# A change to a kernel

A Trainium2 kernel in raw Bass. Each change is traced through the code before it is run; then its result is given, and at the end why.

## The inputs

The reference program's inputs, by name, type and shape:

~~~text
x: float32 [64, 256, 256]
ctx_768: float32 [64, 77, 192]
L0_xattn_Wq: float32 [256, 512]
L0_xattn_Wk: float32 [192, 512]
L0_xattn_Wv: float32 [192, 512]
L0_xattn_Wo: float32 [512, 256]
L0_xattn_bo: float32 [256]
L0_ffn_sim_matrix: float32 [256, 16]
L0_ffn_gates: float32 [16]
L0_ffn_q_proj: float32 [16, 256, 64]
L0_ffn_k_proj: float32 [16, 256, 64]
L0_ffn_v_proj: float32 [16, 256, 64]
L0_ffn_o_proj: float32 [16, 64, 256]
~~~

## The kernel

This version passes the check below. Parts that the changes do not touch are left out, as marked.

~~~python
import concourse.bass as bass
from concourse import mybir
from concourse.alu_op_type import AluOpType as ALU
from contextlib import ExitStack
F32 = mybir.dt.float32
F32R = mybir.dt.float32r
U32 = mybir.dt.uint32
ACT = mybir.ActivationFunctionType
AX = mybir.AxisListType
def xattn_moe_kernel(nc, x, ctx_in, Wq, Wk, Wv, Wo, bo, sim_matrix, gates, q_proj, k_proj, v_proj, o_proj, out, rw_dram):
    B, T, C = x.shape
    NC, DC = ctx_in.shape[1:]
    P = 128
    NT = T // P
    CC = C // P
    INNER = Wq.shape[1]
    D = 64
    H = INNER // D
    HC = INNER // P
    GB = 3
    GROUPS = (B + GB - 1) // GB
    KEYS = GB * NC
    KP = KEYS + KEYS % 2
    TK = KP // 2
# ... lines 25 to 27 left out
    E = sim_matrix.shape[1]
    QKV = 3 * D
    EP = E // 2
# ... lines 31 to 33 left out
    SCALE = D ** -0.5
    MASKED = -1e30
    BIG = 3e38
# ... lines 37 to 48 left out
    assert len(A_ORDER) % A_BANKS == 0
    B_XT, B_QKV = 0, 2
    B_FILLS, B_BANKS = B_QKV + NT * EP, 3
    C_QK, C_S, C_PT, C_PV = 0, 1, 2, 3
    assert B_FILLS % B_BANKS == 0
    HB = H // 2
    def b_at(n, fill):
        return B_FILLS * n + fill + 1
# ... lines 57 to 63 stand in the diff
        return per_batch * n + which + 1
    def on(n):
        return 0 <= n < B
    def job(i, slot):
# ... lines 68 to 75 left out
    with es:
        def sb(name, shape, dt=F32):
            return es.enter_context(nc.sbuf_tensor(name, shape, dt))
        def split(name, shape):
            return sb(name + "_hi", shape, F32R), sb(name + "_lo", shape, F32R)
        def sem(name):
            return es.enter_context(nc.semaphore(name))
# ... lines 83 to 90 left out
        sig = sb("sig", [P, E])
# ... lines 92 to 94 left out
        iota = sb("iota", [P, E])
        xt = sb("xt", [P, NT, C])
        xb = sb("xb", [P, NT, C])
        probs = sb("probs", [P, NT, HN])
        xn = probs[:, :, :].rearrange("p t c -> p (t c)")[:, 0:NT * C].rearrange("p (t c) -> p t c", t=NT)
        x2_first = sb("x2_first", [P, NT, C])
        late_tiles = sb("late_tiles", [P, 2 * NT * C + T])
        x2_tiles = [x2_first, *[late_tiles[:, k * NT * C:(k + 1) * NT * C].rearrange("p (t c) -> p t c", t=NT) for k in range(2)]]
        aT2 = late_tiles[:, 2 * NT * C:]
        stats = [sb(f"stats{k}", [P, NT, 6]) for k in (1, 2)]
        mv = [sb(f"mv{k}", [P, NT, 2]) for k in (1, 2)]
# ... lines 106 to 111 stand in the diff
        both = sb("both", [P, 2, 2, KP], F32R)
        only = sb("only", [P, 2, 2, KP], F32R)
        draft = sb("draft", [P, 2, 4 * C], F32R)
        gq = sb("gq", [P, HC, CC, 2, 2 * NC], F32R)
# ... lines 116 to 122 left out
        rw_all = sb("rw_all", [P, EP, T])
        z = sb("z", [P, NT, E])
# ... lines 125 to 136 left out
        rw = sb("rw", [P, NT, E])
        acc = sb("acc", [P, NT, 2, QKV])
# ... lines 139 to 146 left out
        x2n = mix[:, 2:2 + NT, :]
# ... lines 148 to 159 left out
        def bank_b(fill):
            return banks_b[fill % B_BANKS]
# ... lines 162 to 164 left out
        xt_fill, xt_hi, xt_evac = sem("xt_fill"), sem("xt_hi"), sem("xt_evac")
        s_fill = sem("s_fill")
        pt_fill, pt_hi, pt_evac = sem("pt_fill"), sem("pt_hi"), sem("pt_evac")
        y_fill, y_evac = sem("y_fill"), sem("y_evac")
        ct_fill, ct_hi, ct_evac = sem("ct_fill"), sem("ct_hi"), sem("ct_evac")
        kv_fill, kv_hi, kv_evac = sem("kv_fill"), sem("kv_hi"), sem("kv_evac")
        g_fill, g_hi, g_evac = sem("g_fill"), sem("g_hi"), sem("g_evac")
        u_fill, u_hi, u_evac = sem("u_fill"), sem("u_hi"), sem("u_evac")
        g_in, u_in = sem("g_in"), sem("u_in")
        draft_out = [sem(f"draft_out{k}") for k in range(2)]
        wq_fill, wq_hi = sem("wq_fill"), sem("wq_hi")
        b_fill, b_hi, b_evac = sem("b_fill"), sem("b_hi"), sem("b_evac")
        rT_fill, y2_fill, y2_evac = sem("rT_fill"), sem("y2_fill"), sem("y2_evac")
        c_fill, c_hi, c_evac = sem("c_fill"), sem("c_hi"), sem("c_evac")
        x_in, ct_in, y_out = sem("x_in"), sem("ct_in"), sem("y_out")
        ln_stats = [sem(f"ln_stats{k}") for k in (1, 2)]
        ln_var = [sem(f"ln_var{k}") for k in (1, 2)]
        ln_pow = [sem(f"ln_pow{k}") for k in (1, 2)]
        ln_done = [sem(f"ln_done{k}") for k in (1, 2)]
        rn_step = sem("rn_step")
        xb_ready = sem("xb_ready")
        s_max_ready, p_exp, p_sum_ready, p_ready = sem("s_max_ready"), sem("p_exp"), sem("p_sum_ready"), sem("p_ready")
        top_ready, idx_ready = sem("top_ready"), sem("idx_ready")
        pool_step = sem("pool_step")
        g_ready, e_ready, w_ready, w_sum_ready = sem("g_ready"), sem("e_ready"), sem("w_ready"), sem("w_sum_ready")
        rw_ready, qkv_ready, v2_ready = sem("rw_ready"), sem("qkv_ready"), sem("v2_ready")
        rwT_ready, rwT_out, rw_all_in, aT2_ready = sem("rwT_ready"), sem("rwT_out"), sem("rw_all_in"), sem("aT2_ready")
        p2_exp, p2_sum_ready, p2_ready = sem("p2_exp"), sem("p2_sum_ready"), sem("p2_ready")
        mix_ready, mix_hi, mix_lo = sem("mix_ready"), sem("mix_hi"), sem("mix_lo")
# ... lines 194 to 199 stand in the diff
        sim_raw, sim_sq = [setup[:, P + k * CC * E:P + (k + 1) * CC * E].rearrange("p (a b) -> p a b", a=CC) for k in range(2)]
        sim_n, half_e, iota_i = [setup[:, P + (2 * CC + k) * E:P + (2 * CC + k + 1) * E] for k in range(3)]
        iota_i = iota_i.bitcast(mybir.dt.int32)
        g_dram = nc.dram_tensor("g_dram", (GROUPS, GB, P, HC * CC * 2 * 2 * NC), F32, kind="Internal").ap()
# ... lines 204 to 206 left out
        SP_COLS = EP * T // 2
        stage = [*[mix[:, k * EP // 2:(k + 1) * EP // 2, :].rearrange("p a b -> p (a b)") for k in range(2)],
                 late_tiles[:, 0:SP_COLS]]
        SLOTS = len(stage)
        E4 = E // 4
        def proj_piece(cc, quarter):
# ... lines 213 to 216 left out
            hi, lo = [t[:, cc, E + e0 * QKV:E + e1 * QKV] for t in wqkv]
# ... lines 218 to 228 left out
        def chunked_piece(dst, src, n):
            cols = n * src.shape[2]
            hi, lo = [t.rearrange("p a b -> p (a b)") for t in dst]
            return ([(lambda s: s[:, 0:cols].rearrange("p (a b) -> p a b", a=n), src)], hi,
                    [(lo, hi, slice(0, P), slice(0, cols))])
        def context_piece(dst, src):
            hi, lo = dst
            return ([(lambda s: s[:, 0:INNER], src[0:P, :]), (lambda s: s[0:D, INNER:2 * INNER], src[P:DC, :]),
                     (lambda s: s[D:P, INNER:2 * INNER], src[P:DC, :])], hi[:, :, :].rearrange("p a b -> p (a b)"),
                    [(lo[:, :], hi[:, 0, :], slice(0, P), slice(0, INNER)),
                     (hi[D:P, 1, :], hi[D:P, 1, :], slice(D, P), slice(INNER, 2 * INNER))])
        wo2_rows = o_proj.rearrange("(a e) d b -> (e d) a b", e=2)
        PIECES = [
# ... lines 242 to 246 left out
            *[chunked_piece([t[:, k * EP // 2:(k + 1) * EP // 2, :] for t in wo2],
                            wo2_rows[:, k * EP // 2:(k + 1) * EP // 2, :], EP // 2) for k in range(2)],
        ]
        W_K, W_Q, W_V, W_O, W_QKV, W_O2 = 0, 2, 3, 5, (7, 9, 11, 13), 15
        assert len(PIECES) == W_O2 + 1 and all(piece[1] is None or piece[1].shape[1] <= SP_COLS for piece in PIECES)
# ... lines 252 to 258 stand in the diff
            def load_x(n):
                if n:
                    sp.wait_ge(xb_ready, at(1, n - 1, 0))
                    sp.wait_ge(ln_done[0], at(NT, n - 1, NT - 1))
                sp.dma_start(xt[:, :, :], x[n, :, :].rearrange("(t p) c -> p t c", p=P)).then_inc(x_in, 16)
# ... lines 264 to 279 left out
            def store_u(gm, f):
                hc, slot = f // 2, f % 2
# ... lines 282 to 287 left out
            def load_g(n):
                gm, b = n // GB, n % GB
                for k in range(2):
                    sp.wait_ge(draft_out[k], stored(gm) + 16 * (H // 2))
                if n:
                    sp.wait_ge(s_fill, at(2 * NT, n - 1, 3))
                sp.dma_start(gq[:, :, :, :, :].rearrange("p a b c d -> p (a b c d)").bitcast(F32), g_dram[gm, b, :, :]).then_inc(g_in, 16)
            def load_u(n):
                gm, b = n // GB, n % GB
                for k in range(2):
                    sp.wait_ge(draft_out[k], stored(gm + 1))
                if n:
                    sp.wait_ge(y_fill, at(1, n - 1, 0))
                full = (PC - 1) * P
                sp.dma_start(uo[:, 0:PC - 1, :, :].rearrange("p a b c -> p a (b c)").bitcast(F32),
                             u_dram[gm, b, 0:full, :].rearrange("(a p) x -> p a x", p=P)).then_inc(u_in, 16)
                sp.dma_start(uo[0:REST, PC - 1, :, :].rearrange("p b c -> p (b c)").bitcast(F32),
                             u_dram[gm, b, full:HN, :]).then_inc(u_in, 16)
# ... lines 306 to 312 left out
            def load_weights(pieces):
                for k in pieces:
                    if k >= SLOTS:
                        sp.wait_ge(wt_ready, k - SLOTS + 1)
                    for view, src in PIECES[k][0]:
                        sp.dma_start(view(stage[k % SLOTS]), src).then_inc(wt_in[k % SLOTS], 16)
            load_weights(range(0, 1))
            load_x(0)
            load_weights(range(1, 4))
            load_ctx(1)
            load_weights(range(4, 6))
            def step(i):
                def turn(slot):
                    if job(i, slot):
# ... lines 327 to 329 left out
                        elif kind == "u":
                            store_u(gm, f)
                if i % 3 == 2 and i // 3 + 3 < GROUPS:
                    load_ctx(i // 3 + 3)
# ... lines 334 to 343 stand in the diff
                turn("E2")
                turn("E3")
                turn("M1")
                turn("M2")
                turn("M3")
                if i % 3 != 1 and on(i + 2):
                    load_u(i + 2)
                turn("L1")
                turn("L2")
            for hc, pieces in enumerate(((6,), (7, 8), (9,), (10, 11))):
# ... lines 354 to 363 stand in the diff
        @block.tensor
        def _(pe):
            def product(dst, lhs, rhs, start=True, stop=True):
                nc.tensor.matmul(dst, lhs[1], rhs[0], start=start, stop=False)
                nc.tensor.matmul(dst, lhs[0], rhs[1], start=False, stop=False)
                return nc.tensor.matmul(dst, lhs[0], rhs[0], start=False, stop=stop)
            def part(pair, *at_):
                return [t[at_] for t in pair]
            def freed(slot, i):
                for back in range(A_BANKS, 3 * len(A_ORDER), A_BANKS):
                    place = A_ORDER.index(slot) - back
                    held, at_step = A_ORDER[place % len(A_ORDER)], i + place // len(A_ORDER)
                    if held[:2] == "PT":
                        if on(at_step + 1):
# ... lines 378 to 387 left out
                    elif job(at_step, held):
                        return taken(*job(at_step, held))
                last = [opening for opening in OPENING if bank_job(0, *opening) is bank_a(slot)][-1]
                return taken(0, *last)
            def taken(gm, kind, f):
                if kind == "ct":
                    pe.wait_ge(ct_evac, at(1, gm, 0))
                elif kind == "k":
                    pe.wait_ge(kv_evac, at(H, gm, f))
                elif kind == "v":
                    pe.wait_ge(kv_evac, at(H, gm, HC + f))
                elif kind == "g":
                    pe.wait_ge(g_evac, at(H, gm, f))
                else:
# ... lines 402 to 408 stand in the diff
            def weights(n, piece):
                if n == 0:
                    pe.wait_ge(wt_ready, piece + 1)
            def a_xT(n):
                pe.wait_ge(ln_done[0], at(NT, n, NT - 1))
                for cc in range(CC):
                    for t in range(NT):
                        last = nc.tensor.transpose(bank_a("XT")[:, cc * T + t * P:cc * T + (t + 1) * P],
                                                   xn[:, t, cc * P:(cc + 1) * P], ident[:, :])
                last.then_inc(xt_fill, 1)
# ... lines 419 to 433 left out
            def j_k(gm, hc):
# ... lines 435 to 437 left out
                context_product(bank_job(gm, "k", hc)[:, keys], wk, slice(hc * P, (hc + 1) * P), keys).then_inc(kv_fill, 1)
            def j_v(gm, hc):
                weights(gm, W_V)
                keys = slice(0, KP)
                context_product(bank_job(gm, "v", hc)[:, keys], wv, slice(hc * P, (hc + 1) * P), keys).then_inc(kv_fill, 1)
            def j_g(gm, f):
                hc, cc = f // 2, f % 2
                weights(gm, W_Q)
                pe.wait_ge(kv_evac, at(H, gm, hc))
                keys = slice(0, KP)
                for e in range(2):
                    dst, w_ = bank_job(gm, "g", f)[:, e * KP:e * KP + keys.stop], wq[:, 2 * hc + e, cc * P:(cc + 1) * P]
# ... lines 450 to 452 left out
            def j_u(gm, f):
                hc, tile = f // 2, f % 2
                weights(gm, W_O)
                pe.wait_ge(kv_evac, at(H, gm, HC + hc))
                keys = slice(tile * TK, (tile + 1) * TK)
                for e in range(2):
                    dst, w_ = bank_job(gm, "u", f)[0:keys.stop - keys.start, e * C:(e + 1) * C], wo[:, 2 * hc + e, :]
# ... lines 460 to 462 left out
            def a_s(n, j):
# ... lines 464 to 472 left out
            def a_pT(n, k):
# ... lines 474 to 479 left out
                last.then_inc(pt_fill, 1)
            def a_y(n, t):
# ... lines 482 to 509 left out
            def b_qkv(n, j):
                fill, ep, t = B_QKV + j, j // NT, j % NT
# ... lines 512 to 517 left out
                lo = 0 if ep == 0 else E + 2 * ep * QKV
# ... lines 519 to 523 left out
            def c_qk(n):
# ... lines 525 to 530 left out
            def c_s(n):
                pe.wait_ge(rwT_ready, at(1, n, 0))
                pe.wait_ge(c_evac, c_read(n, C_QK))
                for t in range(NT):
                    keys, dst = (t + 1) * P, bank_c(C_S)[:, t * P:t * P + (t + 1) * P]
# ... lines 536 to 593 left out
            def step(i):
                nxt, ahead, now, before, earlier = [i + d for d in (2, 1, 0, -1, -2)]
                def do(n, fn, *k):
                    if on(n):
                        fn(n, *k)
                def fill(slot, n, fn, *k):
# ... lines 600 to 634 left out
                do(before, b_qkv, 12)
                fill("PT0", ahead, a_pT, 0)
                fill("PT1", ahead, a_pT, 1)
                do(before, b_qkv, 13)
                fill("PT2", ahead, a_pT, 2)
                do(before, b_qkv, 14)
                turn("E3")
                do(before, b_qkv, 15)
                do(now, b_xT, 0)
                do(now, b_xT, 1)
                turn("M1")
                fill("XT", nxt, a_xT)
                turn("M2")
                do(before, c_qk)
# ... lines 649 to 661 stand in the diff
                turn("L2")
            for i in range(-2, B + 2):
                step(i)
        @block.scalar
        def _(act):
            copy = ACT.Copy
            act.wait_ge(small_in, 48)
            nc.scalar.activation(half_e[:, :], sig[:, :], ACT.Exp, scale=-1.0).then_inc(sig_step, 1)
            def split_weights(k):
                hi = PIECES[k][1]
                act.wait_ge(wt_in[k % SLOTS], 16 * loads_before(k))
                nc.scalar.activation(hi, stage[k % SLOTS][:, 0:hi.shape[1]], copy).then_inc(wt_hi, 1)
            def query_weights():
                for k in range(HB):
                    act.wait_ge(wq_fill, k + 1)
                    nc.scalar.activation(wq[:, 2 * k:2 * k + 2, :].rearrange("p a b -> p (a b)"), (banks_b[1:3] + banks_c)[k][:, :], copy,
                                         scale=SCALE).then_inc(wq_hi, 1)
            def a_xT(n):
                act.wait_ge(xt_fill, at(1, n, 0))
                nc.scalar.activation(xT[0][:, :, :].rearrange("p a b -> p (a b)"), bank_a("XT")[:, :], copy).then_inc(xt_hi, 1)
            keys = slice(0, KEYS)
            def j_ct(gm):
# ... lines 684 to 689 left out
                nc.scalar.activation(cT[1][D:P, 1, keys], src[D:P, 1, keys], copy).then_inc(ct_hi, 1)
            def stacks(src, k, cols):
# ... lines 692 to 694 left out
                nc.scalar.activation(both[0:D, k, 1, cols], src[D:P, cols], copy).then_inc(kv_hi, 1)
            def j_k(gm, hc):
                act.wait_ge(kv_fill, at(H, gm, hc))
                if hc >= 2:
                    act.wait_ge(g_fill, at(H, gm, 2 * hc - 3))
                elif gm == 0:
                    act.wait_ge(pad_done, 4)
                else:
                    act.wait_ge(u_fill, at(H, gm - 1, 2 * hc + 5))
                stacks(bank_job(gm, "k", hc), hc % 2, keys)
            def j_v(gm, hc):
                act.wait_ge(kv_fill, at(H, gm, HC + hc))
                if hc < 2:
                    act.wait_ge(g_fill, at(H, gm, 2 * hc + 5))
                else:
                    act.wait_ge(u_fill, at(H, gm, 2 * hc - 3))
                stacks(bank_job(gm, "v", hc), hc % 2, keys)
            def j_g(gm, f):
# ... lines 713 to 717 left out
                dst = draft[:, slot, 0:GB * 4 * NC].rearrange("p (b l h k) -> p l h b k", b=GB, l=2, h=2)
                nc.scalar.activation(dst[:, 0], src.rearrange("p h (b k) -> p h b k", b=GB), copy).then_inc(g_hi, 1)
            def j_u(gm, f):
# ... lines 721 to 723 left out
                dst = draft[0:TK, slot, :].rearrange("p (h l c) -> p l h c", h=2, l=2)
                nc.scalar.activation(dst[:, 0], bank_job(gm, "u", f)[0:TK, :].rearrange("p (h c) -> p h c", h=2), copy).then_inc(u_hi, 1)
            def a_exp(n, j):
                half, t = j // 2, j % 2
                act.wait_ge(s_max_ready, at(2 * NT, n, j))
                for k in range(HB):
                    h = half * HB + k
                    last = nc.scalar.activation(probs[:, t, h * NC:(h + 1) * NC], bank_a(f"S{j}")[:, k * NC:(k + 1) * NC], ACT.Exp,
                                                bias=s_max[:, j, k:k + 1], accum_out=p_sum[:, half, 0, t, k:k + 1])
                last.then_inc(p_exp, 1)
            def a_pT(n, k):
                act.wait_ge(pt_fill, at(3, n, k))
                if k == 1:
                    nc.scalar.activation(pT[0][0:REST, PC - 1, :], bank_a("PT1")[0:REST, 0:T], copy).then_inc(pt_hi, 1)
                else:
                    t = k // 2
                    nc.scalar.activation(pT[0][:, 0:PC - 1, t * P:(t + 1) * P],
                                         bank_a(f"PT{k}")[:, :].rearrange("p (a b) -> p a b", a=PC - 1), copy).then_inc(pt_hi, 1)
            def b_xT(n, t):
                act.wait_ge(b_fill, b_at(n, B_XT + t))
                nc.scalar.activation(x2T[0][:, :, t * P:(t + 1) * P], bank_b(B_XT + t)[:, 0:CC * P].rearrange("p (a b) -> p a b", a=CC),
                                     copy).then_inc(b_hi, 1)
# ... lines 746 to 751 stand in the diff
            def c_qk(n):
                src = bank_c(C_QK)[:, 0:T]
                act.wait_ge(c_fill, c_at(n, C_QK))
                nc.scalar.activation(q_rows[0:D, :], src[0:D, :], copy)
                nc.scalar.activation(k_hi[D:P, :], src[D:P, :], copy)
                nc.scalar.activation(q_stack[D:P, :], src[0:D, :], copy)
                nc.scalar.activation(k_stack[0:D, :], src[D:P, :], copy).then_inc(c_hi, 1)
            def c_exp(n):
                for t in range(NT):
                    keys = slice(t * P, t * P + (t + 1) * P)
                    act.wait_ge(c_evac, c_read(n, C_S) - NT + 1 + t)
                    nc.scalar.activation(p2[:, keys], p2[:, keys], ACT.Exp, bias=m2[:, t:t + 1], scale=-1.0,
# ... lines 764 to 768 left out
            def c_rT(n):
                act.wait_ge(rT_fill, at(1, n, 0))
                if n:
                    act.wait_ge(mix_lo, at(4, n - 1, 0))
                nc.scalar.activation(rwT[:, :], bank_rT[0:E, 0:T], copy).then_inc(rwT_ready, 1)
# ... lines 774 to 782 left out
            def c_pv(n):
                act.wait_ge(c_fill, c_at(n, C_PV))
                nc.scalar.activation(aT2[:, :], bank_c(C_PV)[:, 0:T], copy).then_inc(aT2_ready, 1)
            def c_mix(n, j):
                act.wait_ge(mix_ready, at(4, n, j))
                nc.scalar.activation(mixs[0][:, 2 * j:2 * j + 2, :], mix[:, 2 * j:2 * j + 2, :], copy).then_inc(mix_hi, 1)
            split_weights(W_K)
            for kind, f in OPENING:
# ... lines 791 to 796 stand in the diff
                    j_v(0, f)
                elif kind == "g":
                    j_g(0, f)
                else:
                    j_u(0, f)
                for k in SPLIT_AFTER.get((kind, f), ()):
                    split_weights(k)
            def step(i):
                nxt, ahead, now, before, earlier = [i + d for d in (2, 1, 0, -1, -2)]
                def do(n, fn, *k):
                    if on(n):
                        fn(n, *k)
                def turn(slot):
                    if job(i, slot):
# ... lines 811 to 813 left out
                        elif kind == "k":
                            j_k(gm, f)
                        elif kind == "v":
                            j_v(gm, f)
                        elif kind == "g":
                            j_g(gm, f)
                        else:
# ... lines 821 to 847 stand in the diff
                do(before, c_mix, 2)
                turn("L1")
                do(before, c_mix, 3)
                turn("L2")
# ... lines 852 to 854 left out
        def _(dve):
# ... lines 856 to 864 left out
            def split_weights(k):
                dve.wait_ge(wt_hi, k + 1 if k < CC else k + 1 - CC)
                for lo, hi, rows, cols in PIECES[k][2]:
                    last = V.tensor_tensor(lo, stage[k % SLOTS][rows, cols], hi.bitcast(F32), ALU.subtract)
                last.then_inc(wt_ready, 1)
            def query_weights():
                for k in range(HB):
                    dve.wait_ge(wq_hi, k + 1)
                    for e, rows in enumerate((slice(D, P), slice(0, D))):
                        lo = wq[rows, 2 * k + e, :]
                        last = V.scalar_tensor_tensor(lo, (banks_b[1:3] + banks_c)[k][rows, e * C:(e + 1) * C], SCALE, lo.bitcast(F32),
                                                      ALU.mult, ALU.subtract)
                last.then_inc(wt_ready, 2)
            def ln_a(k, n, src):
                for t in range(NT):
                    V.bn_stats(stats[k][:, t, :], src[:, t, :]).then_inc(ln_stats[k], 1)
                for t in range(NT):
                    dve.wait_ge(ln_stats[k], at(2 * NT, n, t))
# ... lines 883 to 917 stand in the diff
                    V.tensor_scalar(rn[:, 1, :], rn[:, 0, :], TINY, None, ALU.max).then_inc(rn_step, 1)
                else:
                    dve.wait_ge(rn_step, at(3, n, 1))
# ... lines 921 to 923 left out
            def a_xT(n):
                hi, lo = flat(xT, slice(None), slice(None), slice(None))
                dve.wait_ge(xt_hi, at(1, n, 0))
                V.tensor_tensor(lo, bank_a("XT")[:, :], hi.bitcast(F32), ALU.subtract).then_inc(xt_evac, 1)
# ... lines 928 to 939 left out
            def j_k(gm, hc):
                dve.wait_ge(kv_hi, at(H, gm, hc))
                stacks(bank_job(gm, "k", hc), hc % 2, keys)
            def j_v(gm, hc):
                dve.wait_ge(kv_hi, at(H, gm, HC + hc))
                stacks(bank_job(gm, "v", hc), hc % 2, keys)
            def j_g(gm, f):
                dve.wait_ge(g_hi, at(H, gm, f))
                src = bank_job(gm, "g", f)[:, 0:2 * KP].rearrange("p (h x) -> p h x", h=2)[:, :, 0:KEYS]
                dst = draft[:, f % 2, 0:GB * 4 * NC].rearrange("p (b l h k) -> p l h b k", b=GB, l=2, h=2)
                V.tensor_tensor(dst[:, 1], src.rearrange("p h (b k) -> p h b k", b=GB), dst[:, 0].bitcast(F32),
                                ALU.subtract).then_inc(g_evac, 1)
            def j_u(gm, f):
                slot = f % 2
                dve.wait_ge(u_hi, at(H, gm, f))
                dst = draft[0:TK, slot, :].rearrange("p (h l c) -> p l h c", h=2, l=2)
                V.tensor_tensor(dst[:, 1], bank_job(gm, "u", f)[0:TK, :].rearrange("p (h c) -> p h c", h=2), dst[:, 0].bitcast(F32),
                                ALU.subtract).then_inc(u_evac, 1)
            def a_s(n, j):
# ... lines 959 to 961 left out
            def a_psum(n, half):
# ... lines 963 to 966 left out
            def a_pT(n, k):
                dve.wait_ge(pt_hi, at(3, n, k))
                if k == 1:
                    V.tensor_tensor(pT[1][0:REST, PC - 1, :], bank_a("PT1")[0:REST, 0:T], pT[0][0:REST, PC - 1, :].bitcast(F32),
                                    ALU.subtract).then_inc(pt_evac, 1)
                else:
                    cols = slice(k // 2 * P, (k // 2 + 1) * P)
                    V.tensor_tensor(pT[1][:, 0:PC - 1, cols], bank_a(f"PT{k}")[:, :].rearrange("p (a b) -> p a b", a=PC - 1),
                                    pT[0][:, 0:PC - 1, cols].bitcast(F32), ALU.subtract).then_inc(pt_evac, 1)
            def a_y(n):
                dve.wait_ge(y_fill, at(1, n, 0))
                dve.wait_ge(xb_ready, at(1, n, 0))
                V.tensor_tensor(x2_tiles[n % 3][:, :, :].rearrange("p a b -> p (a b)"), bank_a("Y")[:, :],
                                xb[:, :, :].rearrange("p a b -> p (a b)"), ALU.add).then_inc(y_evac, 1)
            def b_xT(n, t):
                dve.wait_ge(b_hi, at(NT, n, t))
                V.tensor_tensor(x2T[1][:, :, t * P:(t + 1) * P], bank_b(B_XT + t)[:, 0:CC * P].rearrange("p (a b) -> p a b", a=CC),
                                x2T[0].bitcast(F32)[:, :, t * P:(t + 1) * P], ALU.subtract).then_inc(b_evac, 1)
            def b_top(n):
                dve.wait_ge(rn_step, at(3, n, 2))
                for t in range(NT):
                    dve.wait_ge(b_fill, b_at(n, B_QKV + t))
                    V.scalar_tensor_tensor(z[:, t, :], bank_b(B_QKV + t)[:, 0:E], rn[:, 2, t:t + 1], sig[:, :],
                                           ALU.mult, ALU.subtract).then_inc(top_ready, 1)
# ... lines 991 to 994 left out
            def b_index(n):
# ... lines 996 to 1001 left out
            def b_wsum(n):
                dve.wait_ge(w_ready, at(1, n, 0))
                V.tensor_reduce(w_sum[:, 0, :], w[:, :, :], AX.X, ALU.add).then_inc(w_sum_ready, 1)
                dve.wait_ge(w_sum_ready, at(2, n, 0))
                V.reciprocal(w_sum[:, 1, :], w_sum[:, 0, :]).then_inc(w_sum_ready, 1)
# ... lines 1007 to 1026 stand in the diff
            def c_qk(n):
                dve.wait_ge(c_hi, at(2, n, 0))
                for stack, hi, rows in ((q_stack, q_rows, slice(0, D)), (k_stack, k_hi, slice(D, P))):
                    last = V.tensor_tensor(stack[rows, :], bank_c(C_QK)[rows, 0:T], hi.bitcast(F32)[rows, :], ALU.subtract)
                last.then_inc(c_evac, 1)
            def c_s(n):
                dve.wait_ge(c_fill, c_at(n, C_S))
                apart(dve)
                for t in range(NT):
                    keys = slice(t * P, t * P + (t + 1) * P)
                    V.tensor_tensor_reduce(out=p2[:, keys], in0=bank_c(C_S)[:, keys], in1=causal[:, T - (t + 1) * P:T],
                                           scale=-SCALE, scalar=BIG, op0=ALU.add, op1=ALU.min,
# ... lines 1039 to 1041 left out
            def c_p(n):
# ... lines 1043 to 1045 left out
                for t in range(NT):
                    keys = slice(t * P, t * P + (t + 1) * P)
                    V.tensor_scalar(p2[:, keys], p2[:, keys], p2_sum[:, 1, t:t + 1], None, ALU.mult).then_inc(p2_ready, 1)
            def c_mix(n, j):
# ... lines 1050 to 1053 left out
                V.tensor_tensor(mix[:, 2 * j:2 * j + 2, :], rw_all[:, 2 * j:2 * j + 2, :],
                                aT2[:, :].unsqueeze(1).to_broadcast([P, 2, T]), ALU.mult).then_inc(mix_ready, 1)
            def c_y(n):
                dve.wait_ge(y2_fill, at(1, n, 0))
                V.tensor_tensor(y[:, :, :].rearrange("p a b -> p (a b)"), bank_y2[:, :],
                                x2_tiles[n % 3][:, :, :].rearrange("p a b -> p (a b)"), ALU.add).then_inc(y2_evac, 1)
# ... lines 1060 to 1066 stand in the diff
                        gm, kind, f = job(i, slot)
                        if kind == "ct":
                            j_ct(gm)
                        elif kind == "k":
                            j_k(gm, f)
                        elif kind == "v":
                            j_v(gm, f)
                        elif kind == "g":
                            j_g(gm, f)
                        else:
                            j_u(gm, f)
# ... lines 1078 to 1133 stand in the diff
                turn("L2")
            dve.wait_ge(small_in, 48)
            V.tensor_tensor(sim_sq[:, :, :], sim_raw[:, :, :], sim_raw[:, :, :], ALU.mult).then_inc(sim_step, 1)
# ... lines 1137 to 1143 stand in the diff
            dve.wait_ge(sim_norm, 4)
            V.reciprocal(sim_n[:, :], sim_n[:, :]).then_inc(sim_step, 1)
            dve.wait_ge(sim_step, 2)
            V.tensor_tensor(sim_sq[:, :, :], sim_raw[:, :, :], sim_n[:, :].unsqueeze(1).to_broadcast([P, CC, E]),
                            ALU.mult).then_inc(sim_step, 1)
            dve.wait_ge(sim_step, 3)
            V.tensor_copy(wsim[0][:, :, :], sim_sq[:, :, :]).then_inc(sim_step, 1)
            dve.wait_ge(sim_step, 4)
            V.tensor_tensor(wsim[1][:, :, :], sim_sq[:, :, :], wsim[0].bitcast(F32)[:, :, :], ALU.subtract).then_inc(sim_step, 1)
            dve.wait_ge(sig_step, 1)
            V.tensor_scalar(half_e[:, :], half_e[:, :], 1.0, None, ALU.add).then_inc(sig_step, 1)
# ... lines 1155 to 1173 left out
        def _(pool):
            G = nc.gpsimd
            CHAIN = 9
            G.memset(ident[:, :], 0.0).then_inc(pool_step, 1)
            G.memset(causal[:, :], 0.0).then_inc(pool_step, 1)
            G.iota(iota_i[:, :], pattern=[[1, E]], base=0, channel_multiplier=0).then_inc(pool_step, 1)
            pool.wait_ge(pool_step, 3)
            G.affine_select(out=ident[:, :], in_=ident[:, :], compare_op=ALU.not_equal, fill=1.0, base=0,
                            pattern=[[-1, P]], channel_multiplier=1).then_inc(consts, 1)
            G.affine_select(out=causal[:, :], in_=causal[:, :], compare_op=ALU.is_ge, fill=MASKED, base=P,
                            pattern=[[-1, T]], channel_multiplier=1).then_inc(pool_step, 1)
            G.tensor_copy(iota[:, :], iota_i[:, :]).then_inc(pool_step, 1)
            pool.wait_ge(pool_step, 5)
            pool.wait_ge(consts, 4)
            START = 5
# ... lines 1189 to 1195 stand in the diff
                if n:
                    pool.wait_ge(ln_done[k], at(NT, n - 1, NT - 1))
# ... lines 1198 to 1203 stand in the diff
                    pool.wait_ge(small_in, 48)
                else:
                    pool.wait_ge(y_evac, at(1, n - 1, 0))
                G.tensor_tensor(xb[:, :, :], xt[:, :, :], bo_all[:, :].unsqueeze(1).to_broadcast([P, NT, C]),
                                ALU.add).then_inc(xb_ready, 1)
            def b_route_1(n):
                pool.wait_ge(top_ready, at(4, n, 3))
                apart(pool)
                G.tensor_scalar(z_top[:, :], top[:, :, 0], 0.0, None, ALU.max).then_inc(pool_step, 1)
                G.tensor_scalar(g[:, :, :], z[:, :, :], 0.0, None, ALU.max).then_inc(pool_step, 1)
                G.tensor_scalar(busy[:, :], top[:, :, 0], 0.0, 2.0 * E, ALU.is_gt, ALU.mult).then_inc(pool_step, 1)
                G.tensor_scalar(act_on[:, :, :], z[:, :, :], 0.0, None, ALU.is_gt).then_inc(pool_step, 1)
                pool.wait_ge(pool_step, chain(n, 1))
                G.tensor_tensor(g[:, :, :], g[:, :, :], z_top[:, :].unsqueeze(2).to_broadcast([P, NT, E]),
                                ALU.subtract).then_inc(g_ready, 1)
                pool.wait_ge(pool_step, chain(n, 2))
                G.tensor_tensor(wanted[:, :, :], iota[:, :].unsqueeze(1).to_broadcast([P, NT, E]),
                                busy[:, :].unsqueeze(2).to_broadcast([P, NT, E]), ALU.subtract).then_inc(pool_step, 1)
            def b_route_2(n):
                pool.wait_ge(idx_ready, at(3, n, 2))
                pool.wait_ge(pool_step, chain(n, 4))
                G.tensor_tensor(off[:, :, :, :], wanted[:, :, :].unsqueeze(2).to_broadcast([P, NT, 2, E]),
                                idxf[:, :, 0:2].unsqueeze(3).to_broadcast([P, NT, 2, E]), ALU.subtract).then_inc(pool_step, 1)
                pool.wait_ge(pool_step, chain(n, 5))
                G.tensor_scalar(picks[:, :, :, :], off[:, :, :, :], 0.0, None, ALU.is_equal).then_inc(pool_step, 1)
                for k in range(2):
                    pool.wait_ge(pool_step, chain(n, 6 + k))
                    G.tensor_tensor(act_on[:, :, :], act_on[:, :, :], picks[:, :, k, :], ALU.add).then_inc(pool_step, 1)
            def b_w(n):
                pool.wait_ge(pool_step, chain(n, 8))
                pool.wait_ge(e_ready, at(1, n, 0))
                G.tensor_tensor(w[:, :, :], w[:, :, :], act_on[:, :, :], ALU.mult).then_inc(w_ready, 1)
            def b_rw(n):
# ... lines 1237 to 1239 left out
                G.tensor_tensor(rw[:, :, :], w[:, :, :], w_sum[:, 1, :].unsqueeze(2).to_broadcast([P, NT, E]),
                                ALU.mult).then_inc(rw_ready, 1)
            def b_sum(n, t):
                pool.wait_ge(b_evac, b_read(n, B_QKV + NT * (EP - 1) + t))
# ... lines 1244 to 1247 left out
                G.tensor_tensor(qkv[:, t, :], acc[:, t, 0, :], acc[:, t, 1, :], ALU.add).then_inc(qkv_ready, 1)
            def c_v(n):
                pool.wait_ge(qkv_ready, at(NT, n, NT - 1))
# ... lines 1251 to 1254 left out
                G.tensor_copy(v2[0][:, :, :, :], v_in).then_inc(v2_ready, 1)
                pool.wait_ge(v2_ready, at(2, n, 0))
                G.tensor_tensor(v2[1][:, :, :, :], v_in, v2[0].bitcast(F32)[:, :, :, :], ALU.subtract).then_inc(v2_ready, 1)
            def a_p(n, half):
                pool.wait_ge(p_sum_ready, at(2, n, half))
                part = probs[:, :, half * HB * NC:(half + 1) * HB * NC].rearrange("p t (h k) -> p t h k", h=HB)
                G.tensor_tensor(part, part, p_sum[:, half, 1, :, :].unsqueeze(3).to_broadcast([P, NT, HB, NC]),
                                ALU.mult).then_inc(p_ready, 1)
            def c_mix(n, j):
                pool.wait_ge(mix_hi, at(4, n, j))
                G.tensor_tensor(mixs[1][:, 2 * j:2 * j + 2, :], mix[:, 2 * j:2 * j + 2, :],
                                mixs[0].bitcast(F32)[:, 2 * j:2 * j + 2, :], ALU.subtract).then_inc(mix_lo, 1)
            def step(i):
                nxt, ahead, now, before, earlier = [i + d for d in (2, 1, 0, -1, -2)]
                def do(n, fn, *k):
                    if on(n):
                        fn(n, *k)
# ... lines 1272 to 1311 left out
~~~

## The check

Each version is built for the chip and then run in the instruction-level simulator with its race detector on. The run must end, and the outputs must be finite and agree with the reference within bounds. A version can fail by a data race, a semaphore race, a deadlock, NaN or inf, wrong values, a read of memory that it has not written, or a refusal by the build. The simulator fills memory that was never written with NaN and refuses most reads of bytes that still belong to an earlier tile.

## Change 1, to the kernel above

~~~diff
--- before.py
+++ after.py
@@ -57,7 +57,8 @@
     def c_at(n, fill):
         return 4 * n + fill + 1
     def b_read(n, fill):
-        return (B_QKV + 2 * NT * EP) * n + (fill + 1 if fill < B_QKV else 2 * fill)
+        assert not B_QKV <= fill < B_QKV + NT
+        return (B_QKV + 2 * NT * (EP - 1)) * n + (fill + 1 if fill < B_QKV else 2 * (fill - NT))
     def c_read(n, fill):
         return 4 * n + (C_QK + 1, C_S + 2, C_PT + 2)[fill]
     def at(per_batch, n, which):
@@ -106,6 +107,8 @@
         pow_in = [sb(f"pow_in{k}", [P, 2, NT]) for k in (1, 2)]
         pow_out = [sb(f"pow_out{k}", [P, 2, NT]) for k in (1, 2)]
         rn = sb("rn", [P, 3, NT])
+        minus = [sb(f"minus{k}", [P, NT]) for k in (1, 2)]
+        shift = [sb(f"shift{k}", [P, NT]) for k in (1, 2)]
         ct = sb("ct", [TK, 2, 2 * P])
         xT = split("xT", [P, CC, T])
         cT = split("cT", [P, 2, KP])
@@ -194,6 +197,8 @@
         consts, wt_in, wt_hi, wt_ready = sem("consts"), [sem(f"wt_in{k}") for k in range(3)], sem("wt_hi"), sem("wt_ready")
         small_in, sig_step, sim_step, sim_norm = sem("small_in"), sem("sig_step"), sem("sim_step"), sem("sim_norm")
         pad_done = sem("pad_done")
+        acc_opened = sem("acc_opened")
+        ln_shift = [sem(f"ln_shift{k}") for k in (1, 2)]
         passed = sem("passed")
         setup = acc[:, :, :, :].rearrange("p a b c -> p (a b c)")
         ones = setup[:, 0:P]
@@ -252,7 +257,7 @@
         def loads_before(piece):
             return sum(len(PIECES[k][0]) for k in range(piece % SLOTS, piece + 1, SLOTS))
         SPLIT_AFTER = {("k", 1): (W_V,), ("k", 2): (W_O - 1, W_O), ("k", 3): (6,), ("v", 0): (7,), ("v", 1): (8,),
-                       ("u", 0): (9,), ("u", 2): (10,), ("u", 7): range(11, len(PIECES))}
+                       ("u", 0): (9,), ("u", 2): (10,)}
         block = es.enter_context(nc.Block())
         @block.sync
         def _(sp):
@@ -334,10 +339,14 @@
                 turn("E0")
                 if on(i + 2) and i + 2 > 0:
                     load_x(i + 2)
-                if on(i + 2):
+                if i == -1:
+                    load_weights((14,))
+                if on(i + 2) and i + 2 > 0:
                     load_g(i + 2)
+                if i == -1:
+                    load_weights((15,))
                 turn("E1")
-                if i % 3 == 2 and on(i + 1):
+                if i % 3 == 2 and on(i + 1) and i + 1 > 0:
                     load_u(i + 1)
                 if on(i - 2):
                     store(i - 2)
@@ -354,10 +363,12 @@
                 store_g(0, 2 * hc)
                 store_g(0, 2 * hc + 1)
                 load_weights(pieces)
-            for hc, pieces in enumerate(((12,), (13,), (), (14, 15))):
+            load_g(0)
+            for hc, pieces in enumerate(((12,), (13,), (), ())):
                 store_u(0, 2 * hc)
                 store_u(0, 2 * hc + 1)
                 load_weights(pieces)
+            load_u(0)
             for i in range(-2, B + 2):
                 step(i)
             sp.wait_ge(y_out, 16 * B)
@@ -402,7 +413,9 @@
                     pe.wait_ge(u_evac, at(H, gm, f))
             def ring_b(n, fill):
                 if n or fill >= B_BANKS:
-                    if fill >= B_BANKS:
+                    if B_QKV <= fill - B_BANKS < B_QKV + NT:
+                        pe.wait_ge(acc_opened, at(NT, n, fill - B_BANKS - B_QKV))
+                    elif fill >= B_BANKS:
                         pe.wait_ge(b_evac, b_read(n, fill - B_BANKS))
                     else:
                         pe.wait_ge(b_evac, b_read(n - 1, fill - B_BANKS + B_FILLS))
@@ -649,13 +662,13 @@
                 do(now, b_qkv, 0)
                 turn("M3")
                 do(now, b_qkv, 1)
+                do(now, b_qkv, 2)
                 do(before, c_s)
-                do(now, b_qkv, 2)
                 fill("Y", ahead, a_y, 0)
+                do(ahead, a_y, 1)
                 do(before, c_pT)
-                do(ahead, a_y, 1)
+                do(now, b_qkv, 3)
                 do(before, c_pv)
-                do(now, b_qkv, 3)
                 do(now, b_qkv, 4)
                 turn("L1")
                 do(now, b_qkv, 5)
@@ -746,6 +759,33 @@
             def b_exp(n):
                 act.wait_ge(g_ready, at(1, n, 0))
                 nc.scalar.activation(w[:, :, :], g[:, :, :], ACT.Exp).then_inc(e_ready, 1)
+            def b_first(n, t):
+                act.wait_ge(rw_ready, at(1, n, 0))
+                act.wait_ge(b_fill, b_at(n, B_QKV + t))
+                if n == 0:
+                    act.wait_ge(sim_step, 5)
+                else:
+                    act.wait_ge(qkv_ready, at(NT, n - 1, t))
+                for e in range(2):
+                    last = nc.scalar.activation(acc[:, t, e, :], bank_b(B_QKV + t)[:, E + e * QKV:E + (e + 1) * QKV], copy,
+                                                scale=rw[:, t, e:e + 1])
+                last.then_inc(acc_opened, 1)
+            def ln_b(k, n, src, dst):
+                act.wait_ge(ln_shift[k], at(1, n, 0))
+                for t in range(NT):
+                    nc.scalar.activation(dst[:, t, :], src[:, t, :], ACT.Identity, bias=shift[k][:, t:t + 1],
+                                         scale=pow_out[k][:, 0, t:t + 1]).then_inc(ln_done[k], 1)
+            def ln1_b(n):
+                if n:
+                    act.wait_ge(xt_fill, at(1, n - 1, 0))
+                    act.wait_ge(pt_fill, at(3, n - 1, 2))
+                ln_b(0, n, xt, xn)
+            def ln2_b(n):
+                if n:
+                    act.wait_ge(b_fill, b_at(n - 1, B_XT + 1))
+                if n > 1:
+                    act.wait_ge(mix_lo, at(4, n - 2, 1))
+                ln_b(1, n, x2_tiles[n % 3], x2n)
             def c_part(n, fill, dst, src):
                 act.wait_ge(c_fill, c_at(n, fill))
                 nc.scalar.activation(dst, src, copy).then_inc(c_hi, 1)
@@ -791,6 +831,7 @@
                 if kind == "ct":
                     j_ct(0)
                     query_weights()
+                    ln1_b(0)
                 elif kind == "k":
                     j_k(0, f)
                 elif kind == "v":
@@ -821,27 +862,41 @@
                             j_u(gm, f)
                 turn("E0")
                 do(before, c_rT)
+                if i == -1:
+                    split_weights(11)
                 do(ahead, a_exp, 0)
                 do(ahead, a_exp, 1)
                 do(ahead, a_exp, 2)
                 do(ahead, a_exp, 3)
+                if i == -1:
+                    split_weights(12)
+                do(now, ln2_b)
                 turn("E1")
                 turn("E2")
                 do(ahead, a_pT, 0)
                 do(ahead, a_pT, 1)
                 do(before, c_rw)
                 do(ahead, a_pT, 2)
+                if i == -1:
+                    split_weights(13)
+                do(nxt, ln1_b)
                 turn("E3")
                 do(now, b_xT, 0)
                 do(now, b_xT, 1)
                 turn("M1")
                 do(nxt, a_xT)
+                if i == -1:
+                    split_weights(14)
+                do(before, c_qk)
                 turn("M2")
-                do(before, c_qk)
                 turn("M3")
+                if i == -1:
+                    split_weights(15)
                 do(before, c_exp)
                 do(now, b_exp)
+                do(now, b_first, 0)
                 do(before, c_pT)
+                do(now, b_first, 1)
                 do(before, c_pv)
                 do(before, c_mix, 0)
                 do(before, c_mix, 1)
@@ -883,35 +938,23 @@
                     apart(dve)
                     V.bn_aggr(mv[k][:, t, :], stats[k][:, t, :]).then_inc(ln_stats[k], 1)
                 dve.wait_ge(ln_stats[k], at(2 * NT, n, 2 * NT - 1))
+                if n:
+                    dve.wait_ge(ln_shift[k], at(1, n - 1, 0))
+                V.tensor_scalar(minus[k][:, :], mv[k][:, :, 0], -1.0, None, ALU.mult).then_inc(ln_var[k], 1)
                 if k == 0:
                     V.tensor_scalar(pow_in[k][:, 0, :], mv[k][:, :, 1], EPS, None, ALU.add).then_inc(ln_var[k], 1)
                 else:
                     V.tensor_scalar(pow_in[k][:, 0, :], mv[k][:, :, 1], EPS, None, ALU.add).then_inc(ln_var[k], 1)
                     V.tensor_scalar(pow_in[k][:, 1, :], mv[k][:, :, 1], float(C), None, ALU.mult).then_inc(ln_var[k], 1)
-            def ln_b(k, n, src, dst):
-                dve.wait_ge(ln_pow[k], at(1, n, 0))
-                for t in range(NT):
-                    V.tensor_scalar(dst[:, t, :], src[:, t, :], mv[k][:, t, 0:1], pow_out[k][:, 0, t:t + 1],
-                                    ALU.subtract, ALU.mult).then_inc(ln_done[k], 1)
             def ln1_a(n):
                 dve.wait_ge(x_in, 16 * (n + 1))
                 ln_a(0, n, xt)
-            def ln1_b(n):
-                if n:
-                    dve.wait_ge(xt_fill, at(1, n - 1, 0))
-                    dve.wait_ge(pt_fill, at(3, n - 1, 2))
-                ln_b(0, n, xt, xn)
             def ln2_a(n):
                 dve.wait_ge(y_evac, at(1, n, 0))
                 ln_a(1, n, x2_tiles[n % 3])
-            def ln2_b(n):
-                if n:
-                    dve.wait_ge(b_fill, b_at(n - 1, B_XT + 1))
-                if n > 1:
-                    dve.wait_ge(mix_lo, at(4, n - 2, 1))
-                ln_b(1, n, x2_tiles[n % 3], x2n)
             def b_norm(n, k):
                 if k == 0:
+                    dve.wait_ge(ln_pow[1], at(1, n, 0))
                     V.tensor_tensor(rn[:, 0, :], pow_out[1][:, 0, :], pow_out[1][:, 1, :], ALU.mult).then_inc(rn_step, 1)
                 elif k == 1:
                     dve.wait_ge(rn_step, at(3, n, 0))
@@ -1007,20 +1050,15 @@
             def b_qkv(n, j):
                 fill, ep, t = B_QKV + j, j // NT, j % NT
                 dve.wait_ge(b_fill, b_at(n, fill))
-                if j == 0:
-                    dve.wait_ge(rw_ready, at(1, n, 0))
-                if ep == 0 and n:
-                    dve.wait_ge(qkv_ready, at(NT, n - 1, t))
                 for k in range(2):
                     e = 2 * ep + k
-                    lo = (E if ep == 0 else 0) + k * QKV
-                    src = bank_b(fill)[:, lo:lo + QKV]
-                    if ep == 0:
-                        V.tensor_scalar(acc[:, t, k, :], src, rw[:, t, e:e + 1], None, ALU.mult).then_inc(b_evac, 1)
+                    src = bank_b(fill)[:, k * QKV:(k + 1) * QKV]
+                    if ep == 1:
+                        dve.wait_ge(acc_opened, at(NT, n, t))
                     else:
                         dve.wait_ge(b_evac, b_read(n, fill - NT) - 1 + k)
-                        V.scalar_tensor_tensor(acc[:, t, k, :], src, rw[:, t, e:e + 1], acc[:, t, k, :],
-                                               ALU.mult, ALU.add).then_inc(b_evac, 1)
+                    V.scalar_tensor_tensor(acc[:, t, k, :], src, rw[:, t, e:e + 1], acc[:, t, k, :],
+                                           ALU.mult, ALU.add).then_inc(b_evac, 1)
             def c_part(n, fill, which, pair, src):
                 dve.wait_ge(c_hi, at(2, n, which))
                 V.tensor_tensor(pair[1], src, pair[0].bitcast(F32), ALU.subtract).then_inc(c_evac, 1)
@@ -1060,7 +1098,7 @@
             def step(i):
                 nxt, ahead, now, before, earlier = [i + d for d in (2, 1, 0, -1, -2)]
                 def do(n, fn, *k):
-                    if on(n) and not (fn in (ln1_a, ln1_b) and n == 0):
+                    if on(n) and not (fn is ln1_a and n == 0):
                         fn(n, *k)
                 def turn(slot):
                     if job(i, slot):
@@ -1078,56 +1116,62 @@
                 do(before, b_qkv, 6)
                 turn("E0")
                 do(before, b_qkv, 7)
+                if i == -1:
+                    split_weights(11)
+                do(ahead, a_s, 0)
                 do(now, ln2_a)
-                do(ahead, a_s, 0)
                 do(before, b_qkv, 8)
                 do(ahead, a_s, 1)
-                do(now, ln2_b)
                 do(before, b_qkv, 9)
                 do(ahead, a_s, 2)
-                do(now, b_norm, 0)
                 do(before, b_qkv, 10)
-                do(now, b_norm, 1)
                 do(ahead, a_psum, 0)
                 do(ahead, a_s, 3)
+                do(now, b_norm, 0)
+                do(nxt, ln1_a)
+                do(now, b_norm, 1)
+                do(ahead, a_psum, 1)
                 do(now, b_norm, 2)
-                do(ahead, a_psum, 1)
                 do(before, b_qkv, 11)
+                if i == -1:
+                    split_weights(12)
                 turn("E1")
                 do(earlier, c_y)
+                do(before, b_qkv, 12)
                 turn("E2")
-                do(nxt, ln1_a)
-                do(before, b_qkv, 12)
                 do(ahead, a_pT, 0)
                 do(ahead, a_pT, 1)
                 do(before, b_qkv, 13)
                 do(ahead, a_pT, 2)
-                do(nxt, ln1_b)
+                if i == -1:
+                    split_weights(13)
                 do(before, b_qkv, 14)
+                do(before, b_qkv, 15)
                 turn("E3")
-                do(before, b_qkv, 15)
                 do(now, b_xT, 0)
                 do(now, b_xT, 1)
                 turn("M1")
                 do(nxt, a_xT)
+                if i == -1:
+                    split_weights(14)
+                do(before, c_qk)
                 turn("M2")
-                do(before, c_qk)
                 do(now, b_top)
+                do(now, b_index)
+                if i == -1:
+                    split_weights(15)
                 do(before, c_s)
-                do(now, b_index)
                 do(before, c_p)
                 turn("M3")
+                do(now, b_wsum)
+                do(ahead, a_y)
                 do(before, c_pT)
-                do(now, b_wsum)
-                do(now, b_qkv, 0)
-                do(now, b_qkv, 1)
-                do(ahead, a_y)
+                do(now, b_qkv, 2)
+                do(now, b_qkv, 3)
                 do(before, c_mix, 0)
-                do(now, b_qkv, 2)
                 do(before, c_mix, 1)
-                do(now, b_qkv, 3)
+                do(now, b_qkv, 4)
                 do(before, c_mix, 2)
-                do(now, b_qkv, 4)
                 do(before, c_mix, 3)
                 turn("L1")
                 do(now, b_qkv, 5)
@@ -1137,7 +1181,6 @@
             ln1_a(0)
             dve.wait_ge(sim_norm, 1)
             V.tensor_copy(sim_n[:, :], bank_b(0)[:, 0:E]).then_inc(sim_norm, 1)
-            ln1_b(0)
             split_weights(0)
             dve.wait_ge(sim_norm, 3)
             V.tensor_scalar(sim_n[:, :], sim_n[:, :], TINY, None, ALU.max).then_inc(sim_norm, 1)
@@ -1189,7 +1232,7 @@
             def chain(n, which):
                 return CHAIN * n + which + 1 + START
             def power(n, k):
-                pool.wait_ge(ln_var[k], at(k + 1, n, k))
+                pool.wait_ge(ln_var[k], at(k + 2, n, k + 1))
                 m = (k + 1) * NT
                 src = pow_in[k][:, :, :].rearrange("p a b -> p (a b)")[:, 0:m]
                 dst = pow_out[k][:, :, :].rearrange("p a b -> p (a b)")[:, 0:m]
@@ -1198,6 +1241,8 @@
                     if k == 1:
                         pool.wait_ge(rn_step, at(3, n - 1, 0))
                 G.tensor_tensor(dst, src, expo[:, 0:m], ALU.pow).then_inc(ln_pow[k], 1)
+                pool.wait_ge(ln_pow[k], at(1, n, 0))
+                G.tensor_tensor(shift[k][:, :], minus[k][:, :], pow_out[k][:, 0, :], ALU.mult).then_inc(ln_shift[k], 1)
             def a_xb(n):
                 pool.wait_ge(x_in, 16 * (n + 1))
                 if n == 0:
~~~

### Trace

1. The diff in order.
- `b_read`: drops fills 2 and 3 from the `b_evac` count.
- New tiles `minus`, `shift` ([128, NT]); new semaphores `acc_opened`, `ln_shift`.
- `SPLIT_AFTER`: pieces 11 to 15 leave the opening. SP: weight loads 14 and 15 move into step -1; `load_g(0)` and `load_u(0)` move to the opening.
- PE: `ring_b` waits on `acc_opened` for two fills; `b_qkv`, `a_y` and `c_s` are reordered.
- ACT: gains `b_first`, `ln_b`, `ln1_b`, `ln2_b`, an opening `ln1_b(0)` and the new places in `step`.
- DVE: loses `ln_b`, `ln1_b`, `ln2_b` and the `ep == 0` products; adds `minus`; `b_norm` waits `ln_pow[1]`; its `do` guard and its order change.
- Pool: `power` waits for one more `ln_var` and writes `shift`.

2. Do the `b_evac` counts agree? The printed calls reach `b_qkv` 15, so with NT = 2, EP = 8 and B_FILLS = 18. DVE makes 2 increments for the xT fills and 2 for each of 14 products, 30 per n, and the formula gives 2 + 2*2*7 = 30. Fill 4 gives 2*(4-2) = 4, its second increment. Fill 17 gives 30. Fill 6, k = 0, waits for 4-1 = 3, the first product of fill 4. The counts close.

3. Can PE refill a bank early? Fills 5 and 6 follow fills 2 and 3 in the ring and wait `acc_opened` for 2n+1 and 2n+2. `b_first` increments once per t, on its second activation. It waits `rw_ready`, which lies downstream of `b_top`, so DVE's read of the same bank is over. Fills 0 to 2 of the next n wait for fills 15 to 17, still counted by `b_evac`. This closes.

4. Who orders `acc` and `rw` now? ACT writes `acc[:, t]` after `qkv_ready` of n-1, or after `sim_step` 5 for n = 0, which is the last of the five printed sim increments. DVE's first accumulation waits `acc_opened`, which also carries `rw_ready`. The waits inside `b_rw` are left out, but ACT's read of `rw` precedes DVE's later products through `acc_opened`. Nothing is found here.

5. Do the layer norm counters match? `ln_var[0]` gets 2 increments per n and Pool waits for at(2, n, 1) = 2n+2. `ln_var[1]` gets 3 and Pool waits for 3n+3. `minus` and `pow_in` are overwritten after `ln_shift` of n-1, and `shift` after `ln_done` of n-1. Pool waits `ln_pow` before it reads `pow_out`. ACT takes [P, 1] bias and scale operands, which the Trainium skill allows (ScalarE: Activation LUTs). These edges close if each `ln_b` runs once per n.

6. Do the moved weights hang? Load 12 waits `wt_ready` 10 (piece 9, after u 0); load 13 waits 11 (piece 10, after u 2). Load 14 waits 12, given by DVE's split 11 early in step -1. Load 15 waits 13 after `load_g(1)`, which needs `s_fill` of n = 0; DVE and ACT pass those scores before or beside split 12. Piece 14 fills `late_tiles[0:1024]`, while `a_y(0)` writes `x2_first`. `ln2_b(0)` on ACT writes `mix` rows 2 and 3, part of slot 0, after `ln_shift[1]`, which follows DVE's split 15 in the DVE stream. No cycle appears. `load_g(0)` waits for 64 on each `draft_out`, exactly the four g stores per slot.

7. Does each `ln1_b` run once? The opening on ACT, after `j_ct(0)` and `query_weights()`, calls `ln1_b(0)`. The step on ACT has `do(nxt, ln1_b)`. At i = -2, `nxt` = 0. DVE used to guard this: `if on(n) and not (fn in (ln1_a, ln1_b) and n == 0)`. ACT's own `do` is only `if on(n): fn(n, *k)`, and `on(0)` is true.

8. Does ACT's loop reach i = -2? Its closing lines are left out. The printed ACT code calls `a_xT` only by `do(nxt, a_xT)`, and the opening branches call only the context jobs, `query_weights`, `ln1_b(0)` and splits. The transpose of n = 0 is needed, PE makes it at i = -2 in `range(-2, B + 2)`, and so ACT must run step -2. `ln1_b(0)` therefore runs twice.

9. Does some wait make the repeat harmless? For n = 0 `ln1_b` has no `xt_fill` or `pt_fill` wait, and `ln_shift[0] >= 1` is already met. The first call takes `ln_done[0]` from 0 to 2, the second to 4. PE's `a_xT(0)` waits for at(2, 0, 1) = 2, met by the first call, and reads `xn` while the second call may write `xn` again. SP's `load_x(1)` waits `xb_ready` 1 and `ln_done[0]` 2, both possible before the second call, and its DMA writes `xt`, which the second call reads. No printed wait makes either follow the second call.

10. What of later batches? The offset persists. PE's `a_xT(1)` waits for 4, already reached by the repeat, although `ln1_b(1)` raises the count only from 4 to 6. So ACT's write of `xn` for n = 1 and PE's read have no semaphore between them. Similarly `load_x(2)` waits for 4 while `ln1_b(1)` still reads `xt`, and Pool's `power(2, 0)` waits for 4 before it overwrites `pow_out` and `shift`. `freed("XT", i)` might order one transpose through a bank's evacuation, depending on left-out lines of `A_ORDER`, but it does not order SP's load or Pool's writes. All the increments come from ACT in order, so the visible failure is unordered memory access more than a contested semaphore.

11. Weighing: the repeat raises `ln_done[0]` two ahead for the whole run, so `xn`, `xt`, `shift` and `pow_out` lose their protecting waits. No wait hangs, since the count is too high, not too low. Wrong values could follow, but the race detector should meet the unordered access first, on `xn` or `xt` around steps -2 and -1. The forecast is a data race.

Verdict before the run: it fails with a data race (chance of passing: 5 in 100).

### Result

The version failed with a data race.

~~~text
RaceCondition: Single-core race (core 0)
READ(probs) without proper synchronization with prior op WRITE(probs) which is Activation instruction #68, but this READ is only synchronized with Activation instructions through #67.
Prior Instruction I-24000 : ACT Activation wait:S[ln_shift1]>=1 out=[dt.float32@probs_set:[[1232, 128], [1, 256]]] in=[dt.float32@xt_set:[[512, 128], [1, 256]], dt.float32@shift1_set:[[2, 128], [1, 1]], dt.float32@pow_out1_set:[[4, 128], [1, 1]], 0] func=ActivationFunctionType.Identity  update:S[ln_done1]++1
Current Instruction I-2189 :  PE Matmult wait:S[ln_done1]>=2 out=[dt.float32@bank_a0_set:[[512, 128], [1, 128]]] in=[dt.float32@ident_set:[[128, 128], [1, 128]], dt.float32@probs_set:[[1232, 128], [1, 128]]] start_tensor_calc=True stop_tensor_calc=True is_transpose=True tile_size=(128, 128) tile_position=(0, 0) 
~~~

## Trying a fix

Steps 7 to 9 found it. Activation #68 is the repeated `ln1_b(0)` write of `probs` (`xn`), behind `ln_shift1` >= 1. PE's transpose I-2189 waits `ln_done1` >= 2, already met by the opening call, so that wait does not order it after #68.

~~~diff
--- before.py
+++ after.py
@@ -880,5 +880,6 @@
                 if i == -1:
                     split_weights(13)
-                do(nxt, ln1_b)
+                if nxt > 0:
+                    do(nxt, ln1_b)
                 turn("E3")
                 do(now, b_xT, 0)
~~~

With step -2 skipped, ACT runs `ln1_b` once per batch and `ln_done[0]` ends batch n at 2n+2, which is what PE, SP and Pool wait for. The opening call stays, so `xn` of batch 0 is still written. `ln2_b` and `b_first` have no opening call to repeat. No tile is added. The main risk is a later fault that this early race hid, such as an ordering against Pool's left-out step. Chance of passing: 80 in 100.

The patched version passed the check.

The run confirms the one-line guard under the check; the patched version was not run on a chip. It is a cure: `nxt > 0` fails only for the call at i = -2, whose work the opening has already done, and it adds no wait and gives up no part of the change. No other printed place shows the slip. The risk that the forecast names in Pool's left-out step is a guess, and no fault showed there.

## Why change 1 failed

The rule comes from the message and the code: a read must be ordered after the write, and where a semaphore count gives that order, the count must be one that is not reached before the write has finished. Before the change DVE ran `ln1_b`, and its guard `not (fn in (ln1_a, ln1_b) and n == 0)` left batch 0 to the opening; the guard did not move with the function.

A chip could be harmed (not run). The repeat for n = 0 writes the same values while `xt` is intact, but the count stays two ahead. `a_xT(1)`'s wait for 4 is met before `ln1_b(1)` writes, and no printed wait keeps `load_x(1)` from overwriting `xt` while the repeat reads it. The Trainium skill (The Big Picture) says engines synchronise only through semaphores.

The trace in hindsight. The forecast was right, and by the real cause. Step 7 decided it, and step 9 named the pair that the check reported.

Step 10 is false about `load_x(2)` and `power(2, 0)`, and step 11 repeats it for later batches. `load_x(2)` waits `xb_ready` 2, which needs `y_evac` 1 from DVE's `a_y(0)`; `power(2, 0)` waits for `ln_var[0]` from DVE's `ln1_a(2)`. Both stand in DVE's stream after `a_xT(1)`, which waits `xt_hi` from an ACT instruction behind `ln1_b(1)`, so both follow its reads although `ln_done[0]` is ahead. Step 11 is also false about `shift` and `pow_out` around the repeat: `power(1, 0)` waits for `ln_var[0]` from DVE's `ln1_a(1)`, which stands after DVE's `a_xT(0)` and so follows the repeat in the same way. The counts hold: 30 `b_evac` increments per n, `ln_var` waits 2n+2 and 3n+3, and `ln_done[0]` at 4 after the repeat where 2 was meant.

Step 8 inferred ACT's loop start from left-out lines; the result bears it out. Step 10's remark on `freed` rests on the left-out `A_ORDER`, and its race between `a_xT(1)` and `ln1_b(1)` was never reached by a run. The patched version, which differs only by `if nxt > 0:`, supports steps 2 to 6 closing the other changes under the check.

To carry over. When a function moves to another engine's stream, compare the two `do` helpers and the prologue calls, and count how often it runs for n = 0. One extra run leaves a cumulative semaphore ahead for every later wait.
